# A change to a kernel

A Trainium2 kernel in Tile. Each change is traced through the code before it is run; then its result is given, and at the end why.

## The inputs

From the reference program:

~~~python
kernel_name = 'mk_macaron_d1_jaxref_r8_0ca6c4'
~~~

The reference program's inputs, by name, type and shape:

~~~text
L0_attn_x: float32 [8, 512, 128]
L0_attn_Wq: float32 [128, 128]
L0_attn_bq: float32 [128]
L0_attn_Wk: float32 [128, 128]
L0_attn_bk: float32 [128]
L0_attn_Wv: float32 [128, 128]
L0_attn_bv: float32 [128]
L0_attn_gamma: float32 [128]
L0_attn_beta: float32 [128]
L0_ffn_ln_gamma: float32 [128]
L0_ffn_ln_beta: float32 [128]
L0_ffn_router_w: float32 [8, 128]
L0_ffn_gate_up_w: float32 [8, 768, 128]
L0_ffn_down_w: float32 [8, 128, 384]
L0_ffn_shared_gate_up_w: float32 [256, 128]
L0_ffn_shared_down_w: float32 [128, 128]
~~~

## The kernel

This version passes the check below. Lines that stand in the diff are not repeated here, as marked.

~~~python
from contextlib import ExitStack
import concourse.bass as bass
import concourse.tile as tile
from concourse import mybir
from concourse.masks import make_identity
from concourse._compat import with_exitstack
F32 = mybir.dt.float32
F16 = mybir.dt.float16
U32 = mybir.dt.uint32
I32 = mybir.dt.int32
AF = mybir.ActivationFunctionType
ALU = mybir.AluOpType
AX = mybir.AxisListType
P = 128
H = 128
NB = 8
W = 4
NE = 8
NF = 3
FF = NF * P
EW = 3 * FF
TOPK = 32
EPS = 1e-5
NEG_SLOPE = 0.01
TINY = 2.0**-126
TAKEN = -3.0e38
NG = 2
GB = NB // NG
GW = GB * W
GT = GW * P
# ... lines 31 to 39 stand in the diff
    tc: tile.TileContext,
    x: bass.AP,
    wqkvT: bass.AP,
    bqk: bass.AP,
    bv: bass.AP,
    attn_gamma: bass.AP,
    attn_beta: bass.AP,
    ffn_gb: bass.AP,
    router_wT: bass.AP,
    expert_w: bass.AP,
    sh_gate_upT: bass.AP,
    sh_downT: bass.AP,
    out: bass.AP,
):
    nc = tc.nc
    x_t = x.rearrange("b (w p) h -> b p w h", p=P)
    out_t = out.rearrange("b (w p) h -> b p w h", p=P)
    const = ctx.enter_context(tc.tile_pool(name="const", bufs=1))
    wts = ctx.enter_context(tc.tile_pool(name="wts", bufs=1))
    xpool = ctx.enter_context(tc.tile_pool(name="xpool", bufs=NB))
    grp = ctx.enter_context(tc.tile_pool(name="grp", bufs=2))
    one = ctx.enter_context(tc.tile_pool(name="one", bufs=1))
    front = ctx.enter_context(tc.tile_pool(name="front", bufs=GB))
    attn = ctx.enter_context(tc.tile_pool(name="attn", bufs=GB))
    work = ctx.enter_context(tc.tile_pool(name="work", bufs=2))
    small = ctx.enter_context(tc.tile_pool(name="small", bufs=2 * GB))
    hid = ctx.enter_context(tc.tile_pool(name="hid", bufs=3))
    gat = ctx.enter_context(tc.tile_pool(name="gat", bufs=4))
    ps_gu = ctx.enter_context(tc.tile_pool(name="ps_gu", bufs=3, space=bass.MemoryType.PSUM))
    ps_t = ctx.enter_context(tc.tile_pool(name="ps_t", bufs=1, space=bass.MemoryType.PSUM))
    ps_y = ctx.enter_context(tc.tile_pool(name="ps_y", bufs=1, space=bass.MemoryType.PSUM))
    ps_m = ctx.enter_context(tc.tile_pool(name="ps_m", bufs=3, space=bass.MemoryType.PSUM))
    dram = ctx.enter_context(tc.tile_pool(name="dram", bufs=1, space=bass.MemoryType.DRAM))
    xs = [xpool.tile([P, W, H], F32, tag="x", name=f"x_{b}") for b in range(NB)]
    for b in range(GB):
        nc.sync.dma_start(xs[b], x_t[b])
    gb = const.tile([P, 2], F32, tag="gb", name="gb")
    nc.sync.dma_start(gb, ffn_gb)
    rwT = const.tile([P, NE], F32, tag="rwT", name="rwT")
    nc.sync.dma_start(rwT, router_wT)
    gus = wts.tile([P, 2, P], F32, tag="gus", name="gu_sh")
    nc.sync.dma_start(gus, sh_gate_upT.rearrange("h (c f) -> h c f", f=P))
    dns = wts.tile([P, H], F32, tag="dns", name="dn_sh")
    nc.sync.dma_start(dns, sh_downT)
    for b in range(GB, NB):
        nc.sync.dma_start(xs[b], x_t[b])
    ew = wts.tile([P, NE * EW], F32, tag="ew", name="ew")
    for e in range(NE):
        nc.sync.dma_start(ew[:, e * EW : (e + 1) * EW], expert_w[e])
    wqkv = const.tile([P, 3, H], F32, tag="wqkv", name="wqkv")
    nc.sync.dma_start(wqkv, wqkvT.rearrange("t h o -> h t o"))
    bqk_sb = const.tile([P, 2], F32, tag="bqk", name="bqk_sb")
    nc.sync.dma_start(bqk_sb, bqk)
    bv_sb = const.tile([P, 1, H], F32, tag="bv", name="bv_sb")
    nc.sync.dma_start(bv_sb[:, 0, :], bv.to_broadcast([P, H]))
    ga_sb = const.tile([P, 1, H], F32, tag="ga", name="ga_sb")
    nc.sync.dma_start(ga_sb[:, 0, :], attn_gamma.to_broadcast([P, H]))
    be_sb = const.tile([P, 1, H], F32, tag="be", name="be_sb")
    nc.sync.dma_start(be_sb[:, 0, :], attn_beta.to_broadcast([P, H]))
    ident = const.tile([P, P], F32, tag="ident", name="ident")
    make_identity(nc, ident)
    mhalf = const.tile([P, GW], F32, tag="mhalf", name="mhalf")
    nc.gpsimd.memset(mhalf, -0.5)
    ones = const.tile([P, P], F32, tag="ones", name="ones")
    nc.gpsimd.memset(ones, 1.0)
    before = const.tile([P, P], F32, tag="before", name="before")
    nc.gpsimd.memset(before, 1.0)
    nc.gpsimd.affine_select(
        before, before, [[1, P]], ALU.is_gt, 0.0, base=0, channel_multiplier=-1
    )
    tri = const.tile([P, NE, NE], F32, tag="tri", name="tri")
    nc.gpsimd.memset(tri, 1.0)
    nc.gpsimd.affine_select(
        tri, tri, [[1, NE], [-1, NE]], ALU.is_ge, 0.0, base=0, channel_multiplier=0
    )
    zero = const.tile([1, H], F32, tag="zero", name="zero")
    nc.gpsimd.memset(zero, 0.0)
    def iota(name, shape, pattern, base=0, channel_multiplier=0, dtype=F32):
        t = const.tile(shape, dtype, tag=name, name=name)
        nc.gpsimd.iota(
            t, pattern, base=base, channel_multiplier=channel_multiplier,
            allow_small_or_imprecise_dtypes=True,
        )
        return t
    rev8 = iota("rev8", [P, 1, NE], [[0, 1], [-1, NE]], base=NE)
    lane = iota("lane", [P, 1, P], [[0, 1], [1, P]])
    tno = iota("tno", [P, 1, NTP], [[0, 1], [1, NTP]])
    fills = iota("fills", [P, 1, GW], [[0, 1], [P, GW]])
    toks = const.tile([P, 2, GW, 1], F16, tag="toks", name="toks")
    for k in range(2):
        sign = 1 - 2 * k
        nc.gpsimd.iota(
            toks[:, k], [[sign * P, GW], [0, 1]], base=sign, channel_multiplier=sign,
            allow_small_or_imprecise_dtypes=True,
        )
    spare = iota("spare", [P, NTP], [[P, NTP]], base=1 + 2 * GT, channel_multiplier=1)
    PAD = GW // 2
    csum = []
    for i in range(2):
        t = const.tile([P, PAD + GW, NE], F32, tag=f"cs{i}", name=f"csum_{i}")
        nc.gpsimd.memset(t[:, 0:PAD, :], 0.0)
        csum.append(t)
    def stats(src, name):
        st = small.tile([P, W, 6], F32, tag="st", name=f"st{name}")
        mv = small.tile([P, W, 2], F32, tag="mv", name=f"mv{name}")
        for w in range(W):
            nc.vector.bn_stats(st[:, w, :], src[:, w, :])
        for w in range(W):
            nc.vector.bn_aggr(mv[:, w, :], st[:, w, :])
        return mv
    def scales(mv, name, factor=1.0, eps=EPS):
        ve = small.tile([P, W], F32, tag="ve", name=f"ve{name}")
        nc.gpsimd.tensor_scalar(ve, mv[:, :, 1], factor, eps, ALU.mult, ALU.add)
        rstd = small.tile([P, W], F32, tag="rstd", name=f"rstd{name}")
        nc.gpsimd.tensor_tensor(rstd, ve, mhalf[:, 0:W], ALU.pow)
        return rstd
    def shifts(mv, rstd, name):
        nb = small.tile([P, W], F32, tag="nb", name=f"nb{name}")
        nc.vector.scalar_tensor_tensor(nb, mv[:, :, 0], -1.0, rstd, ALU.mult, ALU.mult)
        return nb
    def normalize(dst, src, mv, rstd):
        for w in range(W):
            nc.vector.tensor_scalar(
                dst[:, w, :], src[:, w, :], mv[:, w, 0:1], rstd[:, w : w + 1],
                ALU.subtract, ALU.mult,
            )
    def normalize_act(dst, src, rstd, nb):
        for w in range(W):
            nc.scalar.activation(
                dst[:, w, :], src[:, w, :], AF.Identity,
                bias=nb[:, w : w + 1], scale=rstd[:, w : w + 1],
            )
    def transposed(src, name, n=W):
        tp = ps_m.tile([P, W, P], F32, tag="m", name=name)
        for w in range(n):
            nc.tensor.transpose(tp[:, w, :], src[:, w, :], ident)
        return tp
    routed = {}
    class Routing:
        pass
    def begin(key, g):
        r = routed[key, g] = Routing()
        r.rows = dram.tile([1 + GT, H], F32, tag=f"n{key}{g}", name=f"rows_{key}_{g}")
# ... lines 183 to 230 stand in the diff
        full = [P, GW, NE]
        def big(tag):
            return one.tile(full, F32, tag=tag, name=f"{tag}_{key}_{g}")
        def col(tag):
            return one.tile([P, GW, 1], F32, tag=tag, name=f"{tag}_{key}_{g}")
        mx, sm, m0, m1, i0 = (col(t) for t in ("mx", "sm", "m0", "m1", "i0"))
        pr, eq, o0, o1 = (big(t) for t in ("pr", "eq", "o0", "o1"))
        nc.vector.tensor_reduce(mx[:, :, 0], lgs, AX.X, ALU.max)
        nc.vector.tensor_tensor(pr, lgs, mx.to_broadcast(full), ALU.subtract)
        nc.scalar.activation(pr, pr, AF.Exp)
        nc.vector.tensor_reduce(sm[:, :, 0], pr, AX.X, ALU.add)
# ... lines 242 to 248 stand in the diff
            nc.vector.tensor_tensor(eq, eq, rev8.to_broadcast(full), ALU.mult)
            nc.vector.tensor_reduce(i0[:, :, 0], eq, AX.X, ALU.max)
            nc.vector.tensor_tensor(
                o, rev8.to_broadcast(full), i0.to_broadcast(full), ALU.is_equal
# ... lines 253 to 261 stand in the diff
        nc.vector.tensor_copy(a[:, PAD:, :], own)
        step = 1
        while step < GW:
            nc.vector.tensor_tensor(
                c[:, PAD:, :], a[:, PAD:, :], a[:, PAD - step : PAD + GW - step, :], ALU.add
            )
            a, c = c, a
            step *= 2
        rank = ps_m.tile([P, W, P], F32, tag="m", name=f"rank_{key}_{g}")
        rank = rank.rearrange("p a b -> p (a b)")[:, 0 : (GW + 1) * NE]
# ... lines 272 to 278 stand in the diff
        nc.vector.tensor_tensor(
            cmp, cnt.to_broadcast([P, NE, GW]), fills.to_broadcast([P, NE, GW]), ALU.is_gt
        )
        tiles = one.tile([P, 1, NE], F32, tag="tiles", name=f"tiles_{key}_{g}")
        nc.vector.tensor_reduce(tiles[:, 0, :], cmp, AX.X, ALU.add)
        upto = one.tile([P, NE, NE], F32, tag="upto", name=f"upto_{key}_{g}")
        nc.vector.tensor_tensor(upto, tri, tiles.to_broadcast([P, NE, NE]), ALU.mult)
        end = one.tile([P, 1, NE], F32, tag="end", name=f"end_{key}_{g}")
        nc.vector.tensor_reduce(end[:, 0, :], upto, AX.X, ALU.add)
# ... lines 288 to 294 stand in the diff
        for k, o in ((0, o0), (1, o1)):
            nc.vector.tensor_tensor(eq, o, at, ALU.mult)
            nc.vector.tensor_reduce(posf[:, k, :], eq, AX.X, ALU.add)
        pos = one.tile([P, 2 * GW, 1], U32, tag="pos", name=f"pos_{key}_{g}")
        nc.vector.tensor_copy(pos[:, :, 0], posf.rearrange("p k w -> p (k w)"))
        lo = one.tile([P, 2 * GW, 1], U32, tag="lo", name=f"lo_{key}_{g}")
# ... lines 301 to 307 stand in the diff
            ALU.is_equal,
        )
# ... lines 310 to 316 stand in the diff
        for q in range(0, 2 * GW, part):
            lanes = work.tile([P, part, P], F16, tag="lanes", name=f"lanes_{key}_{g}_{q}")
            nc.vector.tensor_tensor(
                lanes, lane.to_broadcast([P, part, P]),
                lo[:, q : q + part, :].to_broadcast([P, part, P]), ALU.is_equal,
            )
            for j in range(part):
                i = q + j
# ... lines 325 to 331 stand in the diff
        nc.vector.scalar_tensor_tensor(r.src, signed, -1.0, signed, ALU.mult, ALU.max)
        whose = one.tile([P, NTP, NE], F32, tag="whose", name=f"whose_{key}_{g}")
        nc.vector.tensor_tensor(
            whose, end.to_broadcast([P, NTP, NE]),
            tno.rearrange("p o t -> p t o").to_broadcast([P, NTP, NE]), ALU.is_le,
        )
        ex = one.tile([P, NTP], F32, tag="ex", name=f"ex_{key}_{g}")
        nc.vector.tensor_reduce(ex, whose, AX.X, ALU.add)
        r.off = grp.tile([P, NTP], I32, tag="off", name=f"off_{key}_{g}")
        nc.vector.tensor_scalar(r.off, ex, float(NE - 1), float(EW), ALU.min, ALU.mult)
        second = one.tile([P, NTP], F32, tag="second", name=f"second_{key}_{g}")
        nc.vector.tensor_scalar(second, signed, 0.0, float(GT), ALU.is_lt, ALU.mult)
        r.dst = grp.tile([P, NTP], U32, tag="dst", name=f"dst_{key}_{g}")
        nc.vector.tensor_tensor(second, second, r.src, ALU.add)
        nobody = one.tile([P, NTP], F32, tag="nobody", name=f"nobody_{key}_{g}")
        nc.vector.scalar_tensor_tensor(nobody, signed, 0.0, spare, ALU.is_equal, ALU.mult)
        nc.vector.tensor_tensor(r.dst, second, nobody, ALU.add)
        th = col("th")
        nc.vector.tensor_tensor(th, m0, m1, ALU.subtract)
        nc.scalar.activation(th, th, AF.Tanh, scale=0.5)
# ... lines 352 to 457 stand in the diff
                nc.vector.scalar_tensor_tensor(
# ... lines 459 to 498 stand in the diff
            m8 = small.tile([P, W, 8], F32, tag="am8", name=f"am8_{b}_{r}")
            for w in range(W):
                nc.vector.max(m8[:, w, :], src[:, w, :])
# ... lines 502 to 594 stand in the diff
    from concourse.bass_utils import run_bass_kernel_spmd
    a = {k: np.asarray(v) for k, v in inputs.items()}
    down = a["L0_ffn_down_w"].transpose(0, 2, 1).reshape(NE, NF, P, H).transpose(0, 2, 1, 3)
    arrays = {
        "x": a["L0_attn_x"],
        "wqkvT": np.stack([a["L0_attn_Wq"].T, a["L0_attn_Wk"].T, a["L0_attn_Wv"].T]),
        "bqk": np.stack([a["L0_attn_bq"], a["L0_attn_bk"]], axis=1),
        "bv": a["L0_attn_bv"][None],
        "attn_gamma": a["L0_attn_gamma"][None],
        "attn_beta": a["L0_attn_beta"][None],
        "ffn_gb": np.stack([a["L0_ffn_ln_gamma"], a["L0_ffn_ln_beta"]], axis=1),
        "router_wT": a["L0_ffn_router_w"].T,
        "expert_w": np.concatenate(
            [a["L0_ffn_gate_up_w"].transpose(0, 2, 1), down.reshape(NE, P, NF * H)], axis=2
        ),
        "sh_gate_upT": a["L0_ffn_shared_gate_up_w"].T,
        "sh_downT": a["L0_ffn_shared_down_w"].T,
    }
    arrays = {f"in_{k}": np.ascontiguousarray(v) for k, v in arrays.items()}
    nc = bacc.Bacc("TRN2", target_bir_lowering=False, num_devices=1)
    args = [
        nc.dram_tensor(k, v.shape, mybir.dt.from_np(v.dtype), kind="ExternalInput").ap()
        for k, v in arrays.items()
    ]
    out = nc.dram_tensor("out_x", a["L0_attn_x"].shape, F32, kind="ExternalOutput").ap()
    with tile.TileContext(nc) as tc:
        kernel_body(tc, *args, out)
    r = run_bass_kernel_spmd(nc, [arrays], core_ids=[0])
    return r.results[0]["out_x"]
~~~

## The check

Each version is built for the chip and then run in the instruction-level simulator with its race detector on. The run must end, and the outputs must be finite and agree with the reference within bounds. A version can fail by a data race, a semaphore race, a deadlock, NaN or inf, wrong values, a read of memory that it has not written, or a refusal by the build. The simulator fills memory that was never written with NaN and refuses most reads of bytes that still belong to an earlier tile. Tile gives a tile its slot at its first write; tiles of one tag take their slots in the order in which the code first writes them, while other ready work may be reordered; a deadlock over slots is found when the kernel is built.

## Change 1, to the kernel above

~~~diff
--- before.py
+++ after.py
@@ -31,9 +31,12 @@
 NT = 2 * GT // P + NE - 1
 NTP = (NT + 3) // 4 * 4
 CH = 4
-LAG = 0
-EACH = 3
-LEAD = 0
+LAG = 4
+LEAST = 1.5
+HEAD = 1.0
+AHEAD = 12
+LAST = 5
+BUDGET = (2.5, 4.2, 4.2, 2.5)
 @with_exitstack
 def kernel_body(
     ctx: ExitStack,
@@ -183,48 +186,52 @@
         r.ys = dram.tile([1 + 2 * GT + NTP * P, H], F32, tag=f"y{key}{g}", name=f"ys_{key}_{g}")
         nc.sync.dma_start(r.rows[0:1, :], zero)
         r.lgs = grp.tile([P, GW, NE], F32, tag="lgs", name=f"lgs_{key}_{g}")
-        r.nT = {}
-    def norm(key, b, on_act):
+        r.nT, r.yg = {}, {}
+    def norm(key, b):
         g, i = divmod(b, GB)
         r = routed[key, g]
         xb = xs[b]
         nm = f"_{key}_{b}"
         mv = stats(xb, nm)
-        yield
+        yield 1.3
         rstd = scales(mv, nm, 1.0 + EPS, EPS * EPS)
-        n = front.tile([P, W, H], F32, tag="n1", name=f"n1_{key}_{b}")
-        if on_act:
-            normalize_act(n, xb, rstd, shifts(mv, rstd, nm))
-        else:
-            normalize(n, xb, mv, rstd)
+        yield 0.2
+        nb = shifts(mv, rstd, nm)
+        n = work.tile([P, W, H], F32, tag="n1", name=f"n1_{key}_{b}")
+        normalize_act(n, xb, rstd, nb)
         rows_t = r.rows[1 : 1 + GT, :].rearrange("(b w p) h -> b p w h", p=P, w=W)
         nc.sync.dma_start(rows_t[i], n)
-        yield
+        yield 0.4
         tp = transposed(n, f"nTp_{key}_{b}")
+        yield 0.2
         nT = r.nT[b] = front.tile([P, W, P], F32, tag="nT", name=f"nT_{key}_{b}")
         nc.scalar.activation(nT, tp, AF.Identity, bias=gb[:, 1:2], scale=gb[:, 0:1])
-        yield
+        yield 0.2
         lg = ps_m.tile([P, W, P], F32, tag="m", name=f"lg_{key}_{b}")
         for w in range(W):
             nc.tensor.matmul(lg[:, w, 0:NE], nT[:, w, :], rwT, start=True, stop=True)
+        yield 0.4
         nc.vector.tensor_copy(r.lgs[:, i * W : (i + 1) * W, :], lg[:, :, 0:NE])
-        yield
+        yield 0.3
     def shared(key, b):
         g = b // GB
         xb, nT = xs[b], routed[key, g].nT[b]
-        pg = ps_gu.tile([P, W, P], F32, tag="gu", name=f"pgs_{key}_{b}")
+        pg = ps_m.tile([P, W, P], F32, tag="m", name=f"pgs_{key}_{b}")
         nc.tensor.matmul(pg, gus[:, 0, :], nT, start=True, stop=True)
-        pu = ps_gu.tile([P, W, P], F32, tag="gu", name=f"pus_{key}_{b}")
-        nc.tensor.matmul(pu, gus[:, 1, :], nT, start=True, stop=True)
+        yield 0.6
         s = work.tile([P, W, P], F32, tag="ss", name=f"ss_{key}_{b}")
         nc.scalar.activation(s, pg, AF.Silu)
+        pu = ps_m.tile([P, W, P], F32, tag="m", name=f"pus_{key}_{b}")
+        nc.tensor.matmul(pu, gus[:, 1, :], nT, start=True, stop=True)
+        yield 0.6
         nc.vector.tensor_tensor(s, pu, s, ALU.mult)
-        yield
+        yield 0.7
         ysh = ps_m.tile([P, W, H], F32, tag="m", name=f"ysh_{key}_{b}")
         for w in range(W):
             nc.tensor.matmul(ysh[:, w, :], s[:, w, :], dns, start=True, stop=True)
+        yield 0.6
         nc.vector.tensor_tensor(xb, ysh, xb, ALU.add)
-        yield
+        yield 0.7
     def route(key, g):
         r = routed[key, g]
         lgs = r.lgs
@@ -242,7 +249,7 @@
         nc.vector.reciprocal(sm, sm)
         nc.vector.tensor_tensor(pr, pr, sm.to_broadcast(full), ALU.mult)
         nc.vector.scalar_tensor_tensor(pr, pr, TINY, pr, ALU.is_ge, ALU.mult)
-        yield
+        yield 0.9
         def first(o, m):
             nc.vector.tensor_reduce(m[:, :, 0], pr, AX.X, ALU.max)
             nc.vector.tensor_tensor(eq, pr, m.to_broadcast(full), ALU.is_equal)
@@ -253,9 +260,9 @@
             )
         first(o0, m0)
         nc.vector.scalar_tensor_tensor(pr, o0, -4.0, pr, ALU.mult, ALU.add)
-        yield
+        yield 1.9
         first(o1, m1)
-        yield
+        yield 1.6
         a, c = csum
         own = big("own")
         nc.vector.tensor_tensor(own, o0, o1, ALU.add)
@@ -272,7 +279,7 @@
         rank = rank.rearrange("p (w e) -> p w e", e=NE)
         nc.tensor.matmul(rank, ones, a[:, PAD - 1 :, :], start=True, stop=False)
         nc.tensor.matmul(rank[:, 0:GW, :], before, own, start=False, stop=True)
-        yield
+        yield 3.0
         cmp = one.tile([P, NE, GW], F32, tag="cmp", name=f"cmp_{key}_{g}")
         cnt = one.tile([P, NE, 1], F32, tag="cnt", name=f"cnt_{key}_{g}")
         nc.vector.tensor_copy(cnt[:, :, 0], rank[:, GW, :])
@@ -288,7 +295,7 @@
         base = one.tile([P, 1, NE], F32, tag="base", name=f"base_{key}_{g}")
         nc.vector.tensor_tensor(base, end, tiles, ALU.subtract)
         nc.vector.tensor_scalar(base, base, float(P), None, ALU.mult)
-        yield
+        yield 1.9
         at = big("at")
         nc.vector.tensor_tensor(at, rank[:, 0:GW, :], base.to_broadcast(full), ALU.add)
         posf = one.tile([P, 2, GW], F32, tag="posf", name=f"posf_{key}_{g}")
@@ -301,7 +308,7 @@
         nc.vector.tensor_scalar(lo, pos, P - 1, None, ALU.bitwise_and)
         hi = one.tile([P, 2 * GW, 1], U32, tag="hi", name=f"hi_{key}_{g}")
         nc.vector.tensor_scalar(hi, pos, 7, None, ALU.logical_shift_right)
-        yield
+        yield 2.2
         hot = one.tile([P, 2 * GW, NTP], F16, tag="hot", name=f"hot_{key}_{g}")
         nc.vector.tensor_tensor(
             hot, tno.to_broadcast([P, 2 * GW, NTP]), hi.to_broadcast([P, 2 * GW, NTP]),
@@ -310,7 +317,7 @@
         for k in range(2):
             h = hot[:, k * GW : (k + 1) * GW, :]
             nc.vector.tensor_tensor(h, h, toks[:, k].to_broadcast([P, GW, NTP]), ALU.mult)
-        yield
+        yield 2.8
         inv = ps_m.tile([P, W, P], F32, tag="m", name=f"inv_{key}_{g}")
         inv = inv.rearrange("p a b -> p (a b)")[:, 0:NTP]
         part = 8
@@ -325,7 +332,7 @@
                 nc.tensor.matmul(
                     inv, lanes[:, j, :], hot[:, i, :], start=(i == 0), stop=(i == 2 * GW - 1)
                 )
-            yield
+            yield 1.3
         r.src = grp.tile([P, NTP], U32, tag="src", name=f"src_{key}_{g}")
         signed = one.tile([P, NTP], F32, tag="signed", name=f"signed_{key}_{g}")
         nc.vector.tensor_copy(signed, inv)
@@ -352,106 +359,97 @@
         r.gates = grp.tile([P, 2, GW], F32, tag="gates", name=f"gates_{key}_{g}")
         nc.vector.tensor_scalar(r.gates[:, 0, :], th[:, :, 0], 0.25, 0.25, ALU.mult, ALU.add)
         nc.vector.tensor_scalar(r.gates[:, 1, :], th[:, :, 0], -0.25, 0.25, ALU.mult, ALU.add)
-        yield
-    def experts(key, g):
-        r = routed[key, g]
-        r.written, r.group = [], f"ys_{key}_{g}"
-        got, offs, hs, ys = {}, {}, {}, {}
-        def fetch(c):
+        yield 1.3
+    last_put = []
+    apart = const.tile([1, 1], F32, tag="apart", name="apart")
+    class Experts:
+        def __init__(self, key, g):
+            self.r, self.nm = routed[key, g], f"{key}_{g}"
+            self.got, self.offs, self.hs, self.ps, self.ys = {}, {}, {}, {}, {}
+            self.group = f"ys_{key}_{g}"
+        def fetch(self, t):
+            last_put.clear()
+            c, j = divmod(t, CH)
+            if j == 0:
+                self.got[c] = gat.tile([P, CH, H], F32, tag="xg", name=f"xg_{self.nm}_{c}")
+            nc.gpsimd.indirect_dma_start(
+                self.got[c][:, j, :], None, self.r.rows,
+                bass.IndirectOffsetOnAxis(ap=self.r.src[:, t : t + 1], axis=0),
+            )
+        def turn(self, c):
             n = min(CH, NT - c * CH)
-            xg = gat.tile([P, CH, H], F32, tag="xg", name=f"xg_{key}_{g}_{c}")
-            for j in range(n):
-                t = c * CH + j
-                nc.gpsimd.indirect_dma_start(
-                    xg[:, j, :], None, r.rows,
-                    bass.IndirectOffsetOnAxis(ap=r.src[:, t : t + 1], axis=0),
-                )
-            got[c] = xg, n
-        def turn(c):
-            xg, n = got[c]
-            tp = transposed(xg, f"xTp_{key}_{g}_{c}", n)
-            xT = gat.tile([P, CH, P], F32, tag="xT", name=f"xT_{key}_{g}_{c}")
+            tp = transposed(self.got[c], f"xTp_{self.nm}_{c}", n)
+            xT = gat.tile([P, CH, P], F32, tag="xT", name=f"xT_{self.nm}_{c}")
             nc.scalar.activation(
                 xT[:, 0:n, :], tp[:, 0:n, :], AF.Identity, bias=gb[:, 1:2], scale=gb[:, 0:1]
             )
             _, vals = nc.values_load_multi_w_load_instructions(
-                r.off[0:1, c * CH : c * CH + CH], engines=[mybir.EngineType.PE],
+                self.r.off[0:1, c * CH : c * CH + CH], engines=[mybir.EngineType.PE],
                 min_val=0, max_val=(NE - 1) * EW,
                 skip_runtime_bounds_check_because="clamped to the last expert's offset",
             )
             for j in range(n):
-                offs[c * CH + j] = vals[j]
-            got[c] = xT, n
-        def up(t):
-            xT = got[t // CH][0][:, t % CH, :]
-            o = offs[t]
-            pg = ps_gu.tile([P, FF], F32, tag="gu", name=f"pg_{key}_{g}_{t}")
+                self.offs[c * CH + j] = vals[j]
+            self.got[c] = xT
+        def up(self, t):
+            xT = self.got[t // CH][:, t % CH, :]
+            o = self.offs[t]
+            pg = ps_gu.tile([P, FF], F32, tag="gu", name=f"pg_{self.nm}_{t}")
             nc.tensor.matmul(pg, xT, ew[:, bass.ds(o, FF)], start=True, stop=True)
-            pu = ps_gu.tile([P, FF], F32, tag="gu", name=f"pu_{key}_{g}_{t}")
+            pu = ps_gu.tile([P, FF], F32, tag="gu", name=f"pu_{self.nm}_{t}")
             nc.tensor.matmul(pu, xT, ew[:, bass.ds(o + FF, FF)], start=True, stop=True)
-            s = hid.tile([P, NF, P], F32, tag="s", name=f"s_{key}_{g}_{t}")
-            sf = s.rearrange("p f t -> p (f t)")
-            nc.scalar.activation(sf, pg, AF.Silu)
-            nc.vector.tensor_tensor(sf, pu, sf, ALU.mult)
-            hs[t] = s
-        def flip(t):
-            s = hs[t]
-            tp = ps_t.tile([P, NF, P], F32, tag="t", name=f"hTp_{key}_{g}_{t}")
+            s = hid.tile([P, NF, P], F32, tag="s", name=f"s_{self.nm}_{t}")
+            nc.scalar.activation(s.rearrange("p f t -> p (f t)"), pg, AF.Silu)
+            self.hs[t], self.ps[t] = s, pu
+        def mult(self, t):
+            sf = self.hs[t].rearrange("p f t -> p (f t)")
+            nc.vector.tensor_tensor(sf, self.ps.pop(t), sf, ALU.mult)
+        def flip(self, t):
+            s = self.hs[t]
+            tp = ps_t.tile([P, NF, P], F32, tag="t", name=f"hTp_{self.nm}_{t}")
             for f in range(NF):
                 nc.tensor.transpose(tp[:, f, :], s[:, f, :], ident)
-            hT = hid.tile([P, NF, P], F32, tag="hT", name=f"hT_{key}_{g}_{t}")
+            hT = hid.tile([P, NF, P], F32, tag="hT", name=f"hT_{self.nm}_{t}")
             nc.scalar.copy(hT, tp)
-            hs[t] = hT
-        def down(t):
-            hT, o = hs.pop(t), offs[t]
+            self.hs[t] = hT
+        def down(self, t):
+            hT, o = self.hs.pop(t), self.offs[t]
             c, j = divmod(t, CH)
             if j == 0:
-                ys[c] = ps_y.tile([P, CH, H], F32, tag="y", name=f"y_{key}_{g}_{c}")
-            y = ys[c]
+                self.ys[c] = ps_y.tile([P, CH, H], F32, tag="y", name=f"y_{self.nm}_{c}")
             for f in range(NF):
                 nc.tensor.matmul(
-                    y[:, j, :], hT[:, f, :], ew[:, bass.ds(o + 2 * FF + f * H, H)],
+                    self.ys[c][:, j, :], hT[:, f, :], ew[:, bass.ds(o + 2 * FF + f * H, H)],
                     start=(f == 0), stop=(f == NF - 1),
                 )
-            if j == CH - 1 or t == NT - 1:
-                yb = gat.tile([P, CH, H], F32, tag="yb", name=f"yb_{key}_{g}_{c}")
-                nc.scalar.copy(yb[:, 0 : j + 1, :], y[:, 0 : j + 1, :])
-                for i in range(j + 1):
-                    u = c * CH + i
-                    put = nc.gpsimd.indirect_dma_start(
-                        r.ys, bass.IndirectOffsetOnAxis(ap=r.dst[:, u : u + 1], axis=0),
-                        yb[:, i, :], None,
-                    )
-                    put = put.ins
-                    tc.declare_no_dep(put, group=r.group, reason="rows of other tokens")
-                    tc.add_to_no_dep_group(r.group, put)
-                    r.written.append(put)
-        chunks = (NT + CH - 1) // CH
-        ahead = 3
-        for c in range(min(ahead, chunks)):
-            fetch(c)
-        for t in range(NT + 2):
-            if t < NT:
-                if t % CH == 0:
-                    c = t // CH
-                    turn(c)
-                    if c + ahead < chunks:
-                        fetch(c + ahead)
-                up(t)
-            if 0 <= t - 1 < NT:
-                flip(t - 1)
-            if 0 <= t - 2 < NT:
-                down(t - 2)
-            yield
+        def bring(self, c):
+            n = min(CH, NT - c * CH)
+            yb = gat.tile([P, CH, H], F32, tag="yb", name=f"yb_{self.nm}_{c}")
+            nc.scalar.copy(yb[:, 0:n, :], self.ys[c][:, 0:n, :])
+            self.ys[c] = yb
+        def put(self, t):
+            c, j = divmod(t, CH)
+            if last_put:
+                nc.gpsimd.memset(apart, 0.0)
+            last_put.append(t)
+            put = nc.gpsimd.indirect_dma_start(
+                self.r.ys, bass.IndirectOffsetOnAxis(ap=self.r.dst[:, t : t + 1], axis=0),
+                self.ys[c][:, j, :], None,
+            ).ins
+            tc.declare_no_dep(put, group=self.group, reason="rows of other tokens")
+            tc.add_to_no_dep_group(self.group, put)
+    def load(key, b):
+        g, i = divmod(b, GB)
+        r = routed[key, g]
+        yg = r.yg[b] = gat.tile([P, 2, W, H], F32, tag="yg", name=f"yg_{key}_{b}")
+        ys_t = r.ys[1 : 1 + 2 * GT, :].rearrange("(k b w p) h -> b k p w h", k=2, p=P, w=W)
+        for k in range(2):
+            nc.sync.dma_start(yg[:, k], ys_t[i, k])
     def combine(key, b):
         g, i = divmod(b, GB)
         r = routed[key, g]
         xb = xs[b]
-        yg = gat.tile([P, 2, W, H], F32, tag="yg", name=f"yg_{key}_{b}")
-        ys_t = r.ys[1 : 1 + 2 * GT, :].rearrange("(k b w p) h -> b k p w h", k=2, p=P, w=W)
-        for k in range(2):
-            nc.sync.dma_start(yg[:, k], ys_t[i, k])
-        yield
+        yg = r.yg[b]
         for w in range(W):
             for k in range(2):
                 q = i * W + w
@@ -459,40 +457,44 @@
                     xb[:, w, :], yg[:, k, w, :], r.gates[:, k, q : q + 1], xb[:, w, :],
                     ALU.mult, ALU.add,
                 )
-        yield
+            if w % 2:
+                yield 1.4
     def attention(b):
         xb = xs[b]
         h = attn.tile([P, W, H], F32, tag="h", name=f"ha_{b}")
         mv = stats(xb, f"_a_{b}")
-        yield
+        yield 1.3
         rstd = scales(mv, f"_a_{b}")
+        yield 0.2
         normalize_act(h, xb, rstd, shifts(mv, rstd, f"_a_{b}"))
         nc.gpsimd.tensor_tensor(xb, xb, be_sb.to_broadcast([P, W, H]), ALU.add)
-        yield
+        yield 0.5
         tp = transposed(h, f"hTp_{b}")
+        yield 0.3
         hT = attn.tile([P, W, P], F32, tag="a0", name=f"haT_{b}")
         nc.scalar.copy(hT, tp)
-        yield
-        qkT = []
+        yield 0.3
+        qkT, pqk = [], []
         for i, s in enumerate("qk"):
             pq = ps_m.tile([P, W, P], F32, tag="m", name=f"p{s}_{b}")
             nc.tensor.matmul(pq, wqkv[:, i, :], hT, start=True, stop=True)
+            yield 0.4
             t = attn.tile([P, W, P], F32, tag=f"a{i + 1}", name=f"{s}T_{b}")
             nc.scalar.activation(t, pq, AF.Identity, bias=bqk_sb[:, i : i + 1])
             qkT.append(t)
-        yield
+        pv = ps_m.tile([P, W, H], F32, tag="m", name=f"pv_{b}")
+        for w in range(W):
+            nc.tensor.matmul(pv[:, w, :], hT[:, w, :], wqkv[:, 2, :], start=True, stop=True)
+        yield 0.4
+        v = attn.tile([P, W, H], F32, tag="v", name=f"v_{b}")
+        nc.vector.tensor_tensor(v, pv, bv_sb.to_broadcast([P, W, H]), ALU.add)
         psc = ps_m.tile([P, W, P], F32, tag="m", name=f"psc_{b}")
         for w in range(W):
             nc.tensor.matmul(psc[:, w, :], qkT[0][:, w, :], qkT[1][:, w, :], start=True, stop=True)
+        yield 0.7
         sc = attn.tile([P, W, P], F32, tag="sc", name=f"sc_{b}")
         nc.scalar.activation(sc, psc, AF.Copy, scale=float(H) ** -0.5)
-        yield
-        pv = ps_m.tile([P, W, H], F32, tag="m", name=f"pv_{b}")
-        for w in range(W):
-            nc.tensor.matmul(pv[:, w, :], hT[:, w, :], wqkv[:, 2, :], start=True, stop=True)
-        v = attn.tile([P, W, H], F32, tag="v", name=f"v_{b}")
-        nc.vector.tensor_tensor(v, pv, bv_sb.to_broadcast([P, W, H]), ALU.add)
-        yield
+        yield 0.3
         tk = attn.tile([P, W, P], F32, tag="a0", name=f"tk_{b}")
         src = sc
         for r in range(TOPK // 8):
@@ -502,93 +504,202 @@
             if r == 0:
                 nm = small.tile([P, W], F32, tag="nm", name=f"nm_{b}")
                 nc.vector.tensor_scalar(nm, m8[:, :, 0], -1.0, None, ALU.mult)
-            yield
+            yield 0.9
             for w in range(W):
                 nc.vector.match_replace(tk[:, w, :], m8[:, w, :], src[:, w, :], TAKEN)
+            src = tk
+            yield 1.1
             if r == 0:
                 for w in range(W):
                     nc.scalar.activation(
                         sc[:, w, :], sc[:, w, :], AF.Exp, bias=nm[:, w : w + 1]
                     )
-            src = tk
-            yield
         nc.vector.scalar_tensor_tensor(sc, tk, TAKEN, sc, ALU.is_equal, ALU.mult)
+        yield 0.7
+        tp = transposed(sc, f"pTp_{b}")
         rs = small.tile([P, W, 1], F32, tag="rs", name=f"rs_{b}")
         nc.vector.tensor_reduce(rs[:, :, 0], sc, AX.X, ALU.add)
         nc.vector.reciprocal(rs, rs)
-        yield
-        tp = transposed(sc, f"pTp_{b}")
+        yield 0.9
         pT = attn.tile([P, W, P], F32, tag="a1", name=f"pT_{b}")
         nc.scalar.copy(pT, tp)
-        yield
+        yield 0.3
         po = ps_m.tile([P, W, H], F32, tag="m", name=f"po_{b}")
         for w in range(W):
             nc.tensor.matmul(po[:, w, :], pT[:, w, :], v[:, w, :], start=True, stop=True)
+        yield 0.4
         o = attn.tile([P, W, H], F32, tag="a2", name=f"o_{b}")
         for w in range(W):
-            nc.scalar.activation(
-                o[:, w, :], po[:, w, :], AF.Copy, scale=rs[:, w, :]
-            )
+            nc.scalar.activation(o[:, w, :], po[:, w, :], AF.Copy, scale=rs[:, w, :])
+        yield 0.4
         nc.vector.scalar_tensor_tensor(o, o, NEG_SLOPE, o, ALU.mult, ALU.max)
+        yield 0.7
         nc.gpsimd.tensor_tensor(o, o, h, ALU.add)
-        yield
+        yield 0.3
         mv = stats(o, f"_o_{b}")
-        yield
+        yield 1.3
         rstd = scales(mv, f"_o_{b}")
+        yield 0.2
         normalize_act(o, o, rstd, shifts(mv, rstd, f"_o_{b}"))
+        yield 0.4
         nc.gpsimd.tensor_tensor(o, o, ga_sb.to_broadcast([P, W, H]), ALU.mult)
+        yield 0.3
         nc.vector.tensor_tensor(xb, xb, o, ALU.add)
-        yield
+        yield 0.7
     def chain(*gens):
         for g in gens:
             yield from g
-    def together(gens, lag=0):
-        gens, n = list(gens), 0
-        live = dict(enumerate(gens))
+    def together(gens, lag=0, least=0.0):
+        live, n = dict(enumerate(gens)), 0
         while live:
+            spent = 0.0
             for i in list(live):
                 if n >= i * lag:
                     try:
-                        next(live[i])
+                        cost = next(live[i])
                     except StopIteration:
                         del live[i]
                         continue
-                    yield
+                    spent += cost
+                    yield cost
             n += 1
-    def side(main, beside, each, lead=0):
-        for _ in range(lead):
-            next(beside, None)
-        for _ in main:
-            for _ in range(each):
-                next(beside, None)
-        for _ in beside:
-            pass
+            if live and spent < least:
+                yield least - spent
+    class Beside:
+        def __init__(self):
+            self.gens, self.credit = [], 0.0
+        def add(self, gen):
+            self.gens.append(gen)
+        def step(self):
+            while self.gens:
+                try:
+                    return next(self.gens[0])
+                except StopIteration:
+                    self.gens.pop(0)
+            return None
+        def spend(self, us):
+            self.credit += us
+            while self.credit > 0:
+                cost = self.step()
+                if cost is None:
+                    self.credit = 0.0
+                    return
+                self.credit -= cost
+        def drain(self, until=lambda: False):
+            while not until() and self.step() is not None:
+                pass
+            self.credit = 0.0
     def blocks(g):
         return range(g * GB, (g + 1) * GB)
-    def run(gen):
-        for _ in gen:
-            pass
-    def per_block(b):
-        return chain(combine(0, b), attention(b), norm(1, b, True), shared(1, b))
-    def between(g):
+    beside = Beside()
+    def attend(g):
+        for b in blocks(g):
+            load(0, b)
         begin(1, g)
-        return chain(together((per_block(b) for b in blocks(g)), LAG), route(1, g))
+        yield 2.0
+        yield from together(
+            (chain(combine(0, b), attention(b), norm(1, b)) for b in blocks(g)), LAG, LEAST
+        )
+        yield from route(1, g)
     def finish(g):
+        for b in blocks(g):
+            load(1, b)
+        yield 2.0
         for b in blocks(g):
             yield from combine(1, b)
             nc.sync.dma_start(out_t[b], xs[b])
-    for g in range(NG):
-        begin(0, g)
-    run(together(norm(0, b, False) for b in blocks(0)))
-    run(route(0, 0))
-    nc.gpsimd.tensor_scalar(dns, dns, 0.5, None, ALU.mult)
-    run(together(shared(0, b) for b in blocks(0)))
-    run(together((chain(norm(0, b, False), shared(0, b)) for b in blocks(1)), 1))
-    side(experts(0, 0), route(0, 1), 1)
-    side(experts(0, 1), between(0), EACH, LEAD)
-    side(experts(1, 0), between(1), EACH, LEAD)
-    side(experts(1, 1), finish(0), 1)
-    run(finish(1))
+    def ready(gen, stage):
+        yield from gen
+        fetchable.add(stage)
+    tc_guard = tc.manual_schedule()
+    with tc_guard:
+        for g in range(NG):
+            begin(0, g)
+        first = Beside()
+        first.add(together(norm(0, b) for b in blocks(0)))
+        first.drain()
+        fetchable = set()
+        nc.gpsimd.tensor_scalar(dns, dns, 0.5, None, ALU.mult)
+        other = Beside()
+        other.add(together((chain(shared(0, b), norm(0, b + GB)) for b in blocks(0)), 1))
+        other.add(together((shared(0, b) for b in blocks(1)), 1))
+        for _ in ready(route(0, 0), 0):
+            other.spend(HEAD)
+        stages = [(0, 0), (0, 1), (1, 0), (1, 1)]
+        ex = []
+        tiles = [(s, t) for s in range(len(stages)) for t in range(NT)]
+        asked = 0
+        def ask(n, upto):
+            nonlocal asked
+            while n and asked < min(upto, len(tiles)) and tiles[asked][0] in fetchable:
+                s, t = tiles[asked]
+                if s == len(ex):
+                    ex.append(Experts(*stages[s]))
+                ex[s].fetch(t)
+                asked += 1
+                n -= 1
+        def chunk_of(i):
+            s, t = tiles[i]
+            return s, t // CH
+        turned = set()
+        def turn(i):
+            if i < len(tiles) and chunk_of(i) not in turned:
+                s, c = chunk_of(i)
+                last = s * NT + min(NT, (c + 1) * CH)
+                if last <= asked:
+                    turned.add((s, c))
+                    ex[s].turn(c)
+        puts, brings = [], []
+        def put(n):
+            while n and puts:
+                s, t = puts.pop(0)
+                ex[s].put(t)
+                n -= 1
+        ask(AHEAD, AHEAD)
+        beside.gens = other.gens
+        beside.add(ready(route(0, 1), 1))
+        for i in range(len(tiles) + 2):
+            s, t = tiles[min(i, len(tiles) - 1)]
+            if i < len(tiles):
+                if t == NT - LAST and s + 1 < len(stages):
+                    beside.drain(lambda: s + 1 in fetchable)
+                ask(2, i + AHEAD)
+                turn(i)
+                ex[s].up(t)
+            budget = BUDGET[s]
+            for j in brings:
+                ex[j[0]].bring(j[1])
+            brings = []
+            beside.spend(budget / 2)
+            if i < len(tiles):
+                ex[s].mult(t)
+                turn(i + 2)
+            if 1 <= i <= len(tiles):
+                u, v = tiles[i - 1]
+                ex[u].flip(v)
+            put(1 if len(puts) <= CH else 2)
+            beside.spend(budget / 2)
+            if 2 <= i:
+                u, v = tiles[i - 2]
+                ex[u].down(v)
+                if v % CH == CH - 1 or v == NT - 1:
+                    c = v // CH
+                    if v == NT - 1:
+                        put(-1)
+                        ex[u].bring(c)
+                        for k in range(c * CH, NT):
+                            ex[u].put(k)
+                        if u == 0 or u == 1:
+                            beside.add(ready(attend(u), u + 2))
+                            beside.add(together((shared(1, b) for b in blocks(u)), 1))
+                        if u == 2:
+                            beside.add(finish(0))
+                    else:
+                        brings.append((u, c))
+                        puts += [(u, k) for k in range(c * CH, (c + 1) * CH)]
+        beside.drain()
+        for _ in finish(1):
+            pass
 def kernel(**inputs):
     import numpy as np
     import concourse.bacc as bacc
~~~

### Trace

1. Hunks in order.
 - Constants: LAG 4, LEAST, HEAD, AHEAD, LAST, BUDGET.
 - `norm`: tag `n1` moves from `front` (4 slots) to `work` (2), always on the Scalar engine, with more yields.
 - `shared`: `pg`/`pu` move from `ps_gu` to `ps_m` (3 banks).
 - `route`: yields gain costs.
 - `experts` becomes class `Experts`: tags xg, xT, yb, s, hT, gu, t, y, and a new const tile `apart`.
 - `load` is split from `combine`: tag `yg`.
 - `attention`: `pv` moves before `psc`, and the Exp moves later.
 - The driver: `together`, `Beside`, `attend`, `finish`, and one tile loop under `tc.manual_schedule()`.

2. Counts. GW=16 and GT=2048, so NT = 32+7 = 39 and NTP = 40. There are ten chunks, the last with 3 tiles. `tiles` has 156 entries and the loop runs i = 0..157. At i=156 `flip` takes tile 155 and `down` takes 154; at i=157 only `down` of 155 runs. `tiles[min(i, len(tiles) - 1)]` keeps the index in range.

3. Gathers. `ask(AHEAD, AHEAD)` gives 12 tiles, chunks 0 to 2. At iteration i, `ask(2, i + AHEAD)` brings the count to i+12. Chunk c first writes `xg` at i=4c-11, while chunk c-4 is read by `turn(i + 2)` at i=4c-18, so 4 slots suffice. At a boundary where nothing was fetchable, `beside.drain(lambda: s + 1 in fetchable)` runs at t=34. The count then goes 41, 43, 45, 47 by t=37. `turn(39)` needs 43, so it fires there. The last chunk reads `[:, 0:n, :]` with n=3, all written. Can `drain` end without the stage? `attend(0)` is added at i=40 and needed at stage 1, t=34; `attend(1)` is added at i=79 and needed at stage 2, t=34. Both are in the queue.

4. Scatters. `down` with v%4=3 appends to `brings` and `puts`. The next iteration runs `bring` before `put`, so `self.ys[c]` is then the SBUF copy. The single `ps_y` bank is next written by that iteration's `down`, after the `bring`. At v=38, `put(-1)` empties the list, since n stays nonzero; chunk 8 was already brought. Chunk 9 is then brought and put. Only afterwards is `attend(u)` added, so every `load` follows every put of its table in trace order. `declare_no_dep` with the group lifts order among puts, as in the old code; the load is outside the group. `r.written` disappears and no printed line read it. `apart` is written only by gpsimd and read by nobody.

5. Program order matters under `manual_schedule`. The exact rule of that context is not in the printed lines. Taken per engine, a cycle arises if a PE write waits for a slot whose reader sits on its queue behind work needing a later PE instruction. The main loop's Silu is such work, so bank demand is counted there.

6. `attend`, lag 4. Per-block steps: combine 0-1, attention 2-31, norm 32-38. A block ends a step holding a `ps_m` bank at steps 5, 7, 8, 9, 10, 21, 23, 35, 37. Blocks sit 4 apart, so the pairs at a round's end are 9 with 5, 21 with 9, 35 with 23; at most two are held, partial rounds included. A `turn` in between makes three. This fits.

7. `shared`, lag 1: banks held after steps 0, 1, 3. After `ysh_0` in round 3 the held set is pu1, pg2, ysh0: three. At the round's end it is ysh0, pu2, pg3: three. A `turn(i + 2)` there would want a fourth. Is its wait cyclic? The next `shared` step in either case is a Vector read (`mult` of pu1, or the add of ysh0). `ex[s].mult(t)` is traced before the turn and needs only earlier PE work. The following `beside.spend(budget / 2)` adds at least 1.25 against a debt below 0.7, so that read is traced before the next `up`. The wait resolves. `ss` has 2 slots: `ysh_0` reads s0 in round 3 before s2 is written.

8. The prelude has four `norm` streams in lockstep (lag 0). `n1` has 2 slots, and `tp` wants four of three banks. Scalar queue: n0, n1, n2, n3, nT0...; PE queue: t0, t1, t2, t3, lg0.... n2 waits for t0 and n3 for t1, while t3 waits for nT0, which follows n3. t0 and t1 need only n0 and n1, so no cycle closes on per-engine queues. lg3 waits for the Vector copy of lg0, which needs only lg0. A scheduler that insisted on one global order would stick here; that is the residual risk.

9. `route(0, 0)` beside `other` at 1 µs a step. When rank is allocated, pu1 is held; pg2 and then ysh0 follow, a fourth. ysh0 waits for the Vector read of pu1, behind route work on rank, whose matmuls precede ysh0 on PE. At `inv` the held set is ysh1, pu2, pg3. The read of pu2 stands behind the first `lanes` write, which needs no PE result. Both resolve, and no main loop runs yet. Later routes run after the block streams, so rank or inv meets only a turn.

10. The chain of `shared` and `norm` at lag 1: step 7 writes n1 and step 8 reads it, and the leading block goes first in each round, so 2 slots suffice. nT of block 4 takes the slot of block 0, whose two matmuls are already traced.

11. `attn` tags. a0 holds hT over steps 6-9 and tk over 13-20: at most three of 4 live. a1 is 8-10 and 22-23; a2 is 9-10 and 24-31. These fit. h, v and sc have one per block. `yg` has 4 slots filled at once; the next four loads come after the previous combines, since `Beside` runs its queue in order and `finish(1)` follows `drain`.

12. `grp` has 2 slots: src, off, dst and gates of (1,0) are first written in `route(1, 0)`, after stage 0's fetches, puts and combines. (1,1) likewise follows (0,1). `one` tiles serve one route at a time.

13. Values. The Exp on `sc` is traced after the first `match_replace` read it, and later rounds read `tk`. The final `is_equal` line reads both after that. `norm(0)` now uses x·rstd − mean·rstd; the Trainium skill gives the Scalar affine a single fp32 rounding, so only near ties in routing could move. `norm(1)` already used this form. `dns` is halved before any `shared`.

14. Engines and memory. gpsimd touches no PSUM (`ve`, `rstd`, `xb`, `o` and `apart` are in SBUF), as the Trainium skill's PSUM page requires. PSUM stays at 3+1+1+3 = 8 banks, and SBUF shrinks by about 4 KiB through n1. Offsets loaded early stay in `self.offs` until `down`; two chunks' values are live, which is a little more register pressure than before.

15. Weighing. No unwritten read, misordered scatter or shape fault appears. The riskiest accesses are the `ps_m` and `n1` writes of the lockstep prelude, closed only if waits are judged per engine. In the main loop, the turn beside a full `ps_m` is closed by the Vector read in the following `spend`. The forecast is a pass, with a slot deadlock as the leading alternative.

Verdict before the run: it passes the check (chance of passing: 69 in 100).

### Result

The version passed the check.

## Why change 1 passed

A near version deadlocked:

~~~text
DeadlockException: Deadlock detected!
Tile nT_1_4_5095 (needed by I-5096, InstActivation from kernel.py::208) is waiting for a slot of tag 'nT' of pool 'front' (bufs=4); all of that tag's slots are held by nT_1_0_3153, nT_1_1_3252, nT_1_2_3349, nT_1_3_3416.
If the tiles on a line above must be live at the same time, raise bufs= for their tag or give some of them another tag.
  line 733, in kernel: with tile.TileContext(nc) as tc:
~~~

From that version to this one:

~~~diff
--- before.py
+++ after.py
@@ -692,8 +692,6 @@
                         if u == 0 or u == 1:
                             beside.add(ready(attend(u), u + 2))
-                            if u == 1:
-                                beside.add(together((shared(1, b) for b in blocks(0)), 1))
+                            beside.add(together((shared(1, b) for b in blocks(u)), 1))
                         if u == 2:
-                            beside.add(together((shared(1, b) for b in blocks(1)), 1))
                             beside.add(finish(0))
                     else:
~~~

The place most easily broken is tag `nT` of pool `front`, with `bufs=4`. `norm` writes one `nT` per block, and a slot frees only after `shared` has issued the two matmuls that read it. `Beside.step` always takes `self.gens[0]`, so the order of the `add` calls is the order of issue.

Here `beside.add(together((shared(1, b) for b in blocks(u)), 1))` directly follows `attend(u)`. The readers of blocks 0 to 3 therefore precede the `nT` writes of blocks 4 to 7 inside `attend(1)`.

In the near version, `shared(1, b)` for `blocks(0)` was added only at `u == 1`, behind `attend(1)`. Block 4's Activation needed a fifth slot while `nT_1_0` to `nT_1_3` held all four, and their readers stood later in the queue. The message names this set: `nT_1_4_5095`, needed by I-5096.

The message and the code fit this reading: a write deadlocks at build when the instructions that free its slot stand behind work that needs that same write. In the near version the TensorE matmuls of `shared(1, 0)` stand behind the `lg` matmuls of block 4, which read `nT_1_4`. A later place in the code is not enough alone: in the prelude of the passing version the fourth `tp` write is traced before the Activation that reads the first `tp`, and `ps_m` has three slots. How finely that context orders different engines is not printed. The kernel before the change was protected by `per_block`, which chained `shared(1, b)` straight after `norm(1, b, True)`.

On a chip. No chip run of this version is shown, and a pass in the simulator leaves that open.

The trace in hindsight. The forecast was right. The deciding fact was only half reached: step 10 checks `nT` where block 4 takes block 0's slot in the key 0 stream, and step 11 states that `Beside` runs its queue in order, but neither applies this to `nT` between `attend(0)` and `attend(1)`, the pair that broke the near version. Step 15 ranks the `ps_m` and `n1` writes of the prelude as riskiest instead. The passing build settles the slot doubts of steps 7, 8 and 9 for Tile. Steps 5 and 8 rested on a guess about `manual_schedule`, whose rule is not printed. The recounts of steps 3, 6, 7 and 9 hold.

To carry over. When work is moved into an in-order queue under a manual schedule, list for each tag the generators that write it and those that last read it, and check that the readers are queued before the write that needs slot `bufs` + 1.
